# A change to a kernel

A Trainium2 kernel in Tile. Each change is traced through the code before it is run; then its result is given, and at the end why.

## The inputs

From the reference program:

~~~python
kernel_name = 'mk_gnn_preln_d1_gnn_r8_e49cb8'
_drawn_inputs = setup_inputs
def setup_inputs(seed: int=0):
    np.random.seed(seed)
    _w = jnp.asarray
    def _rec_inputs():
        import jax
        import jax.numpy as jnp
        _gk = jax.random.key(seed)
        x = -0.0003713 + 1 * jax.random.normal(jax.random.fold_in(_gk, 1), (6250, 256), jnp.float32)
        src = jax.random.randint(jax.random.fold_in(_gk, 2), (100000,), 0, 6250, jnp.int32)
        dst = jax.random.randint(jax.random.fold_in(_gk, 3), (100000,), 0, 6250, jnp.int32)
        _o = jnp.argsort(dst, stable=True)
        src = src[_o]
        dst = dst[_o]
        return (x, src, dst)
    x, src, dst = _rec_inputs()
    def _L0_gnn_setup():
        import jax, jax.numpy as jnp
        import numpy as np
        N = 6250
        E = 100000
        C = 256
        NOUT = 64
        NL = 4
        def _glorot(key, shape):
            fan_in, fan_out = (shape[-2], shape[-1])
            lim = np.sqrt(6.0 / (fan_in + fan_out)).astype(np.float32)
            return jax.random.uniform(key, shape, jnp.float32, -lim, lim)
        key = jax.random.key(seed)
        ks = jax.random.split(key, 16)
        inp = {'x': jax.random.normal(ks[0], (N, C), jnp.float32), 'src': jax.random.randint(ks[1], (E,), 0, N, jnp.int32), 'dst': jax.random.randint(ks[2], (E,), 0, N, jnp.int32), 'W1s': _glorot(ks[3], (NL - 1, C, C)), 'b1s': jax.random.normal(ks[4], (NL - 1, C), jnp.float32) * 0.01, 'W2s': _glorot(ks[5], (NL - 1, C, C)), 'b2s': jax.random.normal(ks[6], (NL - 1, C), jnp.float32) * 0.01, 'W3s': _glorot(ks[7], (NL - 1, C, C)), 'b3s': jax.random.normal(ks[8], (NL - 1, C), jnp.float32) * 0.01, 'cW1': _glorot(ks[9], (C, C)), 'cb1': jax.random.normal(ks[10], (C,), jnp.float32) * 0.01, 'cW2': _glorot(ks[11], (C, NOUT)), 'cb2': jax.random.normal(ks[12], (NOUT,), jnp.float32) * 0.01, 'cW3': _glorot(ks[13], (NOUT, C)), 'cb3': jax.random.normal(ks[14], (C,), jnp.float32) * 0.01}
        return inp
    _L0_gnn_all = _L0_gnn_setup()
    _L0_gnn_in = {k: v for k, v in _L0_gnn_all.items() if k in ('W1s', 'b1s', 'W2s', 'b2s', 'W3s', 'b3s', 'cW1', 'cb1', 'cW2', 'cb2', 'cW3', 'cb3')}
    del _L0_gnn_all
    return {'x': x, 'src': src, 'dst': dst, 'L0_gnn_W1s': _L0_gnn_in['W1s'], 'L0_gnn_b1s': _L0_gnn_in['b1s'], 'L0_gnn_W2s': _L0_gnn_in['W2s'], 'L0_gnn_b2s': _L0_gnn_in['b2s'], 'L0_gnn_W3s': _L0_gnn_in['W3s'], 'L0_gnn_b3s': _L0_gnn_in['b3s'], 'L0_gnn_cW1': _L0_gnn_in['cW1'], 'L0_gnn_cb1': _L0_gnn_in['cb1'], 'L0_gnn_cW2': _L0_gnn_in['cW2'], 'L0_gnn_cb2': _L0_gnn_in['cb2'], 'L0_gnn_cW3': _L0_gnn_in['cW3'], 'L0_gnn_cb3': _L0_gnn_in['cb3']}
def setup_inputs(seed=0):
    import zlib
    import numpy as np
    out = dict(_drawn_inputs(seed))
    spreads = {}
    factors = {'x': 36.531,
     'L0_gnn_b1s': 64.0,
     'L0_gnn_b2s': 39.015,
     'L0_gnn_b3s': 29.823,
     'L0_gnn_cb1': 200.0,
     'L0_gnn_cb2': 200.0,
     'L0_gnn_cb3': 200.0}
    for name, (base, spread) in spreads.items():
        noise = np.random.default_rng([zlib.crc32(name.encode()), seed]).standard_normal(out[name].shape)
        drawn = base * np.exp(spread * noise) if base else spread * noise
        out[name] = jnp.asarray(drawn.astype(out[name].dtype))
    for name, factor in factors.items():
        out[name] = (out[name] * factor).astype(out[name].dtype)
    return out
~~~

## The kernel

This version passes the check below. Parts that the changes do not touch are left out, as marked.

~~~python
import math
from contextlib import ExitStack
import concourse.bass as bass
import concourse.tile as tile
from concourse import mybir
from concourse.masks import make_identity
from concourse._compat import with_exitstack
F32 = mybir.dt.float32
I32 = mybir.dt.int32
U8 = mybir.dt.uint8
U16 = mybir.dt.uint16
F32R = mybir.dt.float32r
BF16 = mybir.dt.bfloat16
AF = mybir.ActivationFunctionType
OP = mybir.AluOpType
PSUM = bass.MemoryType.PSUM
DRAM = bass.MemoryType.DRAM
P = 128
def reach(edges, nodes, blocks, z=4.0):
    m, f, caps, d = blocks * P, 0.0, [], 0
    up, down = math.log(1.0 / nodes), math.log(1.0 - 1.0 / nodes)
    for d in range(64):
        f = min(1.0, f + math.exp(math.lgamma(edges + 1) - math.lgamma(d + 1)
                                  - math.lgamma(edges - d + 1) + d * up + (edges - d) * down))
# ... lines 25 to 48 left out
):
# ... lines 50 to 56 left out
    NT = -(-N // P)
    LAST = N - (NT - 1) * P
    EC = -(-E // P)
# ... lines 60 to 78 left out
    idx = const.tile([P, NSLOT], I32, name="idx")
    lo = const.tile([P, NSLOT], F32, name="lo")
    off = const.tile([1, NSLOT], I32, name="off")
    slots = dram.tile([P * NSLOT, 1], I32, name="slots")
# ... lines 83 to 104 left out
    def norm_relu(pool):
        for t0, n in groups:
            xt = load_x(pool, t0, n)
            for i in range(n):
# ... lines 109 to 117 left out
                nc.vector.tensor_scalar(h, xt[:, i, :], mv[:, 0:1], rstd[:, 0:1],
                                        op0=OP.subtract, op1=OP.mult)
                nc.scalar.activation(acc3[:, t0 + i, :], h, AF.Relu)
            rows_io(tables[0], t0, n, acc3[:, t0:t0 + n, :], False)
    with tc.tile_pool(name="prep", bufs=1) as prep, tc.tile_pool(
# ... lines 123 to 125 left out
    ) as pps, tc.tile_pool(name="prep_ps1", bufs=1, space=PSUM) as pps1:
        fill = prep.tile([P, NSLOT], I32, name="fill")
# ... lines 128 to 131 left out
        full, rest = divmod(E, EC)
        dst_i = prep.tile([P, EC], I32, name="dst_i")
        nc.vector.memset(dst_i, NT * P)
        src_i = prep.tile([P, EC], I32, name="src_i")
        nc.vector.memset(src_i, N)
        for a, e in ((dst_i, dst), (src_i, src)):
            nc.sync.dma_start(
                out=a[:full, :], in_=e[0:full * EC].rearrange("(p c) -> p c", c=EC)
            )
            if rest:
                nc.sync.dma_start(
                    out=a[full:full + 1, :rest],
                    in_=e[full * EC:E].rearrange("(p c) -> p c", p=1),
                )
        hi_i = prep.tile([P, EC], I32, name="hi_i")
        nc.vector.tensor_scalar(hi_i, dst_i, 7, None, op0=OP.arith_shift_right)
        hi = prep.tile([P, EC], F32, name="hi")
        nc.vector.tensor_copy(hi, hi_i)
        lo_i = prep.tile([P, EC], I32, name="lo_i")
        nc.vector.tensor_scalar(lo_i, dst_i, P - 1, None, op0=OP.bitwise_and)
        packed = prep.tile([P, EC], I32, name="packed")
# ... lines 153 to 156 left out
        ones_row = prep.tile([P, EC], F32, name="ones_row")
        nc.vector.memset(ones_row, 1.0)
        before_i = prep.tile([P, P], I32, name="before_i")
        nc.gpsimd.iota(before_i, pattern=[[1, P]], base=0, channel_multiplier=-1)
        before = prep.tile([P, P], F32, name="before")
        nc.vector.tensor_scalar(before, before_i, 0.0, None, op0=OP.is_gt)
# ... lines 163 to 165 left out
        eq = prep.tile([P, NB, EC], U8, name="eq")
        cnt = prep.tile([P, NB], F32, name="cnt")
        for b in range(NB):
            nc.vector.tensor_scalar(eq[:, b, :], hi, float(b), None, op0=OP.is_equal,
                                    op1=OP.add, accum_out=cnt[:, b:b + 1])
        tot = pps1.tile([P, NB], F32, name="tot")
        nc.tensor.matmul(tot, ones, cnt, start=True, stop=True)
        tiles_i = prep.tile([P, NB], I32, name="tiles_i")
        nc.vector.tensor_scalar(tiles_i, tot, float(P - 1), None, op0=OP.add)
# ... lines 175 to 178 left out
        nc.vector.tensor_tensor_scan(ends, ones_row[:, :NB], tiles, 0.0, op0=OP.mult, op1=OP.add)
        base = prep.tile([P, NB], F32, name="base")
        nc.vector.tensor_sub(base, ends, tiles)
        nc.vector.tensor_scalar(base, base, float(P), -1.0, op0=OP.mult, op1=OP.add)
        prior = pps1.tile([P, NB], F32, name="prior")
        nc.tensor.matmul(prior, before, cnt, start=True, stop=True)
# ... lines 185 to 187 left out
        tt_i = prep.tile([P, 1], I32, name="tt_i")
        nc.vector.tensor_scalar(tt_i[:NB], tot_t[:NB], float(P - 1), None, op0=OP.add)
# ... lines 190 to 197 left out
        nc.vector.tensor_scalar(begun[:NT], iota_t[:NT], first[:NT, 0:1], None, op0=OP.is_ge)
        for s in range(0, NSLOT, 512):
# ... lines 200 to 202 left out
            nc.vector.tensor_scalar(off[:, s:s + w], row[:, :w], -1.0, float(C),
                                    op0=OP.add, op1=OP.mult)
        rank = prep.tile([P, EC], F32, name="rank")
        nc.vector.memset(rank, 0.0)
        for b in range(NB):
            run = pps.tile([P, EC], F32, name="run")
            nc.vector.tensor_tensor_scan(run, ones_row, eq[:, b, :], base[:, b:b + 1],
                                         op0=OP.mult, op1=OP.add)
            nc.vector.copy_predicated(rank, eq[:, b, :], run)
        slot = prep.tile([P, EC], I32, name="slot")
        nc.vector.tensor_copy(slot, rank)
        lane = prep.tile([P, EC], I32, name="lane")
        nc.vector.tensor_scalar(lane, slot, P - 1, None, op0=OP.bitwise_and)
        nc.vector.tensor_scalar(slot, slot, 7, None, op0=OP.arith_shift_right)
        addr = prep.tile([P, EC], I32, name="addr")
        nc.vector.scalar_tensor_tensor(addr, lane, float(NSLOT), slot, op0=OP.mult, op1=OP.add)
        scatters = []
        for c in range(EC):
            st = nc.gpsimd.indirect_dma_start(
                out=slots[:, :],
                out_offset=bass.IndirectOffsetOnAxis(ap=addr[:, c:c + 1], axis=0),
# ... lines 224 to 230 left out
        held = prep.tile([P, NSLOT], I32, name="held")
# ... lines 232 to 239 left out
        held_lo = prep.tile([P, NSLOT], I32, name="held_lo")
# ... lines 241 to 273 left out
    hots = ctx.enter_context(tc.tile_pool(name="hots", bufs=AHEAD + 4))
    ps_e = ctx.enter_context(tc.tile_pool(name="ps_e", bufs=3, space=PSUM))
    ps_m = ctx.enter_context(tc.tile_pool(name="ps_m", bufs=5, space=PSUM))
    def aggregate(table):
        rows, hot, at = {}, {}, {}
        def ready(j):
            rows[j] = gath.tile([P, C], F32, name="rows")
            nc.gpsimd.indirect_dma_start(
                out=rows[j], out_offset=None, in_=table[:, :],
                in_offset=bass.IndirectOffsetOnAxis(ap=idx[:, j:j + 1], axis=0),
# ... lines 284 to 301 left out
    def dense(hin, k, w, b, m, width, name):
# ... lines 303 to 305 left out
        for i in range(mc):
# ... lines 307 to 310 left out
            nc.scalar.activation(ht[:mp, i, :width], ps[:mp, :width], AF.Relu, bias=b[:mp, i:i + 1])
# ... lines 312 to 384 left out
):
# ... lines 386 to 392 left out
    NT = -(-N // P)
    LAST = N - (NT - 1) * P
    GD = 4
    NSUB = 2 * NT
    GSUB = 64 // GD
    TWO = GD // 2
    HW = NT * TWO
    STEP = 64
    assert NT <= STEP and 2 * STEP * TWO <= 256
    W = 512
    AHEAD = 3
    BATCH = 4
    UNITS = 2 * GSUB // BATCH
    EB = -(-E // P)
    NEAR = 11 * P
    EC = 892
    FULL = 112
    SLOTS, KR, PAD = 32, 64, P
    assert NSUB < P and FULL * EC < E <= FULL * EC + EC + 1
    NS = 24
    U = NT - NS
# ... lines 414 to 431 left out
    HIGH = BATCH * GD
# ... lines 433 to 438 left out
    def column(slot):
        kind, b = seq[slot]
        return b - NS if kind == "u" else U + NS - 1 - b
# ... lines 442 to 448 left out
    clT = const.tile([P, 3, GSUB, 2 * BUILT], BF16, name="clT")
    begins = const.tile([P, NS], F32, name="begins")
    place = const.tile([P, 1], F32, name="place")
    idxN = const.tile([P, end_of], I32, name="idxN")
# ... lines 453 to 455 left out
    ids = const.tile([P, NS], I32, name="ids")
# ... lines 457 to 459 left out
    cT, weigh, loT = clT[:, 0], clT[:, 1], clT[:, 2]
# ... lines 461 to 466 left out
    padded = dram.tile([E + KR], I32, name="padded")
    joined = dram.tile([E], I32, name="joined")
# ... lines 469 to 498 left out
    def place_rows(key, ap, b, sb):
# ... lines 500 to 502 left out
        got = nc.gpsimd.indirect_dma_start(
            out=ap, out_offset=bass.IndirectOffsetOnAxis(ap=ids[:, b:b + 1], axis=0),
# ... lines 505 to 566 left out
    def after(ins, reason, what=None):
# ... lines 568 to 575 left out
    def ask(n):
        for _ in range(min(n, len(asks))):
            to, at = asks.pop(0)
            got = nc.gpsimd.indirect_dma_start(
                out=to, out_offset=None, in_=joined.rearrange("(o e) -> o e", o=1),
                in_offset=bass.IndirectOffsetOnAxis(ap=at, axis=1),
            )
            after(got, "edges are asked for a few at a time")
    def look(pool):
        firsts_i = pool.tile([1, EB], I32, name="near_i", bufs=1)
# ... lines 586 to 589 left out
        run = pool.tile([P, EC + 1], I32, name="run", bufs=1)
        nc.gpsimd.memset(run, FAR)
        both = pool.tile([P, EC], I32, name="both", bufs=1)
        nc.gpsimd.memset(both, 0)
        for e, t, m in ((dst, run, EC + 1), (src, both, EC)):
            nc.sync.dma_start(out=t[:FULL, :], in_=bass.AP(tensor=e.tensor, offset=e.offset,
                                                           ap=[[EC, FULL], [1, m]]))
            nc.sync.dma_start(out=t[FULL:FULL + 1, :E - FULL * EC],
                              in_=e[FULL * EC:E].rearrange("(o e) -> o e", o=1))
# ... lines 599 to 604 left out
        edge = pool.tile([P, GSUB + 1], F32, name="edge", bufs=1)
        nc.gpsimd.iota(edge, pattern=[[-GD, GSUB + 1]], base=0, channel_multiplier=0,
# ... lines 607 to 610 left out
        nc.vector.scalar_tensor_tensor(both, run[:, :EC], 13, both, op0=OP.logical_shift_left,
                                       op1=OP.bitwise_or)
        nc.scalar.dma_start(out=joined[0:FULL * EC].rearrange("(p c) -> p c", c=EC),
                            in_=both[:FULL, :])
        nc.scalar.dma_start(out=joined[FULL * EC:E].rearrange("(o e) -> o e", o=1),
                            in_=both[FULL:FULL + 1, :E - FULL * EC])
        half = pool.tile([P, 2], F32, name="half", bufs=1)
        junk = pool.tile([P, NEAR], BF16, name="ws", bufs=1)
        for h in range(2):
            e0, e1 = h * (EB // 2), EB // 2 if h == 0 else EB
            ps = ps_m.tile([P, W], F32, name="ps")
            nc.tensor.matmul(ps[:NSUB, :e1 - e0], ones[0:1, :NSUB], firsts[:, e0:e1],
                             start=True, stop=True)
            nc.vector.tensor_scalar(junk[:NSUB, e0:e1], ps[:NSUB, :e1 - e0], low[:NSUB, 0:1], None,
                                    op0=OP.is_lt, op1=OP.add, accum_out=half[:NSUB, h:h + 1])
        at = pool.tile([P, 1], F32, name="at_f", bufs=1)
        nc.vector.tensor_tensor(at[:NSUB], half[:NSUB, 0:1], half[:NSUB, 1:2], OP.add)
        nc.vector.tensor_scalar(at[:NSUB], at[:NSUB], -1.0, float(P), op0=OP.add, op1=OP.mult)
        nc.vector.tensor_scalar(at[:NSUB], at[:NSUB], 0.0, float(E - NEAR), op0=OP.max, op1=OP.min)
        at_i = pool.tile([P, 1], I32, name="at_i", bufs=1)
        nc.vector.tensor_copy(at_i[:NSUB], at[:NSUB])
        near_i = pool.tile([P, NEAR], I32, name="near_i", bufs=1)
        nc.gpsimd.indirect_dma_start(
            out=near_i[:NSUB, :], out_offset=None, in_=dst.rearrange("(o e) -> o e", o=1),
            in_offset=bass.IndirectOffsetOnAxis(ap=at_i[:NSUB, 0:1], axis=1),
        )
        yield
        nc.gpsimd.iota(place, pattern=[[0, 1]], base=0, channel_multiplier=1,
                       allow_small_or_imprecise_dtypes=True)
        for b in range(NS):
            nc.gpsimd.memset(limit[:, b:b + 1], float(caps[b] if b < max(KS) else SLOTS - 1))
        node = pool.tile([P, GSUB], F32, name="node", bufs=1)
        nc.gpsimd.iota(node, pattern=[[STEP * GD, GSUB]], base=0, channel_multiplier=STEP * 64,
                       allow_small_or_imprecise_dtypes=True)
        yield
        near = pool.tile([P, NEAR], F32, name="near", bufs=1)
        nc.vector.tensor_scalar(near[:NSUB], near_i[:NSUB], low[:NSUB, 0:1], None, op0=OP.subtract)
        less = pool.tile([P, GSUB + 1], F32, name="less", bufs=1)
        junk2 = near_i.bitcast(BF16)[:, :NEAR]
        DV = 11
        for k in range(GSUB + 1 - DV):
            for q in range(2 * k, min(2 * k + 2, DV)):
                nc.vector.tensor_scalar(junk[:NSUB], near[:NSUB], float(GD * q), None,
                                        op0=OP.is_lt, op1=OP.add, accum_out=less[:NSUB, q:q + 1])
            q = DV + k
            nc.scalar.activation(junk2[:NSUB], near[:NSUB], AF.Sign, bias=edge[:NSUB, q:q + 1],
                                 accum_out=less[:NSUB, q:q + 1])
            yield
        nc.vector.tensor_scalar(less[:NSUB, DV:], less[:NSUB, DV:], -0.5, float(NEAR // 2),
                                op0=OP.mult, op1=OP.add)
        first = pool.tile([P, GSUB + 1], F32, name="first", bufs=1)
        nc.vector.tensor_scalar(first[:NSUB], less[:NSUB], at[:NSUB, 0:1], None, op0=OP.add)
        starts = pool.tile([NSUB, GSUB], I32, name="starts", bufs=1)
        nc.vector.tensor_scalar(starts, first[:NSUB, :GSUB], float(E - P), None, op0=OP.min)
        wd = pool.tile([P, GSUB, P], I32, name="wd", bufs=1)
        for q in range(GSUB):
            asks.append((wd[:NSUB, q, :], starts[:, q:q + 1]))
        ask(GSUB // 4)
        ps = ps_m.tile([P, W], F32, name="ps")
        whole = pool.tile([P, P], F32, name="f", bufs=1)
        nc.vector.tensor_copy(whole[:NSUB], first[:NSUB, 0:1].to_broadcast([NSUB, P]))
        nc.tensor.matmul(ps[:, :NS], whole[:NSUB, :], ident[:NSUB, 0:2 * NS:2],
                         start=True, stop=True)
        nc.scalar.copy(begins, ps[:, :NS])
        yield
        H = GSUB // 4
        for q0 in range(0, GSUB, H):
            cut = slice(q0, q0 + H)
            ask(len(asks) - (GSUB - q0 - H))
            r = pool.tile([P, H, P], F32, name="rel", bufs=1)
            f = pool.tile([P, H, P], F32, name="f", bufs=1)
            hi = pool.tile([P, H, P], I32, name="hi", bufs=1)
            nc.vector.tensor_scalar(hi[:NSUB], wd[:NSUB, cut, :], 7, None,
                                    op0=OP.arith_shift_right)
            nc.vector.tensor_tensor(r[:NSUB], hi[:NSUB],
                                    node[:NSUB, cut, None].to_broadcast([NSUB, H, P]), OP.subtract)
            nc.vector.tensor_scalar(hi[:NSUB], wd[:NSUB, cut, :], P - 1, None, op0=OP.bitwise_and)
            nc.scalar.copy(f[:NSUB], hi[:NSUB])
            yield
            for t, o in ((r, cT), (f, loT)):
                for i in range(0, H, 4):
                    ps = ps_m.tile([P, W], F32, name="ps")
                    for k in range(4):
                        nc.tensor.transpose(ps[:, k * NSUB:(k + 1) * NSUB], t[:NSUB, i + k, :],
                                            ident[:NSUB, :NSUB])
                    v = ps[:, :4 * NSUB].rearrange("p (q s) -> p q s", q=4)
                    nc.scalar.copy(o[:, q0 + i:q0 + i + 4, :2 * U], v[:, :, 2 * NS:])
                    if t is r:
# ... lines 699 to 720 stand in the diff
        nc.vector.tensor_scalar(wrong[:NSUB, 2:3], less[:NSUB, GSUB:], float(NEAR), None,
# ... lines 722 to 727 stand in the diff
        nc.vector.tensor_reduce(total, bad[:1, :4], axis=mybir.AxisListType.X, op=OP.add)
        nc.vector.tensor_scalar(good, total, 0.0, None, op0=OP.is_equal)
        yield
    def stored_later(pool):
        zero = pool.tile([P, C], F32, name="b3b", bufs=1)
        nc.gpsimd.memset(zero, 0.0)
        yield
        for t in tables:
            nc.sync.dma_start(out=t[N:N + PAD, :], in_=zero)
        nc.sync.dma_start(out=padded[0:E].rearrange("(o e) -> o e", o=16),
                          in_=src.rearrange("(o e) -> o e", o=16))
        nc.sync.dma_start(out=padded[E:E + KR].rearrange("(o e) -> o e", o=1),
                          in_=src[E - KR:E].rearrange("(o e) -> o e", o=1))
        yield
    def ranking(pool):
        consts = pool.tile([P, 2, P], BF16, name="consts", bufs=1)
        one_b, upon = consts[:, 0], consts[:, 1]
        nc.gpsimd.memset(one_b, 1.0)
        nc.gpsimd.tensor_scalar(upon, colf, place[:, 0:1], -1.0, op0=OP.is_gt, op1=OP.add)
        nc.gpsimd.tensor_copy(what[:, :, 0], place[:, 0:1].to_broadcast([P, NS]))
        nc.gpsimd.tensor_copy(what[:, :, 1], colf[:, :NS])
        one_f = pool.tile([P, 1], F32, name="one_f", bufs=1)
        nc.gpsimd.memset(one_f, 1.0)
        yield
        lag = pool.tile([P, P], F32, name="rel", bufs=1)
        nc.gpsimd.iota(lag, pattern=[[1, P]], base=0, channel_multiplier=-GD,
                       allow_small_or_imprecise_dtypes=True)
        SUB = P // GD
        row = pool.tile([P, 2], F32, name="row", bufs=1)
        nc.vector.memset(row[:, 0:1], 0.0)
        for t in range(1, GD):
            nc.vector.tensor_scalar(row[:, 1:2], place, float(SUB * t), float(P - 1), op0=OP.is_ge,
                                    op1=OP.mult)
            nc.vector.tensor_tensor(row[:, 0:1], row[:, 0:1], row[:, 1:2], OP.add)
        nc.vector.tensor_scalar(row[:, 1:2], row[:, 0:1], 0.0, None, op0=OP.is_gt)
        less_t = pool.tile([P, 2, P], BF16, name="less_t", bufs=1)
        nc.vector.tensor_scalar(less_t[:SUB, 1], lag[:SUB], float(GD - 1), -1.0, op0=OP.is_equal,
                                op1=OP.mult)
        nc.vector.tensor_scalar(lag, lag, row[:, 0:1], None, op0=OP.add)
        this = pool.tile([P, P], F32, name="f", bufs=1)
        nc.vector.tensor_scalar(this, lag, 0.0, None, op0=OP.is_equal)
        nc.vector.tensor_scalar(lag, lag, -1.0, row[:, 1:2], op0=OP.is_equal, op1=OP.mult)
        nc.vector.tensor_tensor(less_t[:, 0], this, lag, OP.subtract)
        yield
        step = pool.tile([P, GD + 1, 2 * NS, GSUB], BF16, name="wd", bufs=1)
        for t in range(GD + 1):
            nc.vector.tensor_scalar(step[:, t], cN, float(STEP * t), None, op0=OP.is_ge)
        yield
        ps = ps_m.tile([P, W], F32, name="ps")
        for t in range(GD + 1):
            for g in range(NS):
                o, c = (SUB * t, g) if t < GD else (0, NS + g)
                nc.tensor.matmul(ps[o:o + SUB, c:c + 1],
                                 step[:, t, 2 * g:2 * g + 2].rearrange("p h q -> p (h q)"),
                                 one_b[:, 0:1], start=True, stop=True)
        yield
        upto = pool.tile([P, 2, NS], BF16, name="upto", bufs=1)
        nc.scalar.copy(upto[:, 0], ps[:, :NS])
        nc.scalar.copy(upto[:SUB, 1], ps[:SUB, NS:2 * NS])
        ps = ps_m.tile([P, W], F32, name="ps")
        nc.tensor.matmul(ps[:, :NS], less_t[:, 0], upto[:, 0], start=True, stop=False)
        nc.tensor.matmul(ps[:, :NS], less_t[:SUB, 1], upto[:SUB, 1], start=False, stop=True)
        yield
        small = pool.tile([P, NS], BF16, name="small", bufs=1)
        nc.scalar.copy(small, ps[:, :NS])
        nc.scalar.copy(what[:, :, 2], ps[:, :NS])
        yield
        D2 = DEG // 2
        deg = pool.tile([P, NS], F32, name="deg", bufs=1)
        nc.vector.tensor_scalar(deg, small, float(DEG - 1), None, op0=OP.min)
        hots = []
        for d in range(2):
            hot = pool.tile([P, D2, NS], BF16, name=("f", "hi")[d], bufs=1)
            nc.vector.tensor_tensor(hot, deg[:, None, :].to_broadcast([P, D2, NS]),
                                    colf[:, d * D2:(d + 1) * D2, None].to_broadcast([P, D2, NS]),
                                    OP.is_equal)
            hots.append(hot)
        ps = ps_m.tile([P, W], F32, name="ps")
        nc.tensor.matmul(ps[:, :NS], upon, small, start=True, stop=False)
        nc.tensor.matmul(ps[:, :NS], one_b, small, start=False, stop=True)
        at = pool.tile([P, NS], I32, name="at_i", bufs=1)
# ... lines 809 to 812 left out
        runs, pss = [], []
# ... lines 814 to 821 left out
        for d in range(2):
            run = pool.tile([P, D2, NS], F32, name=("rel", "near")[d], bufs=1)
            runs.append(run)
            flat = run.rearrange("p d g -> p (d g)")
            nc.vector.tensor_tensor_scan(flat, one_f[:, 0:1].to_broadcast([P, D2 * NS]),
                                         pss[2 * d][:, :D2 * NS], 0.0 if d == 0 else last[:, 0:1],
                                         op0=OP.mult, op1=OP.add)
# ... lines 829 to 831 left out
            nc.vector.tensor_tensor(run, run, hots[d], OP.mult)
# ... lines 833 to 835 left out
        for d in range(2):
            nc.vector.tensor_reduce(rank[:, d], runs[d].rearrange("p d g -> p g d"),
                                    axis=mybir.AxisListType.X, op=OP.add)
        where = pool.tile([P, 2, NS], I32, name="where", bufs=1)
# ... lines 840 to 843 left out
        bits = pool.tile([P, 3, NS], I32, name="bits", bufs=1)
# ... lines 845 to 850 left out
    def normed(pool, ps_t, ps_z):
# ... lines 852 to 869 left out
                stats = pool.tile([P, nc.vector.BN_STATS_DIM], F32, name="stats", bufs=4)
                nc.vector.bn_stats(stats, xs[i // G * G][:, i % G, :])
                got = nc.vector.bn_aggr(mv[:, i, :], stats)
            if s == 2:
                landed[:] = [got.ins.name]
            if (i0 + n) % G == 0 or i0 + n == NT:
                t0 = (i0 + n - 1) // G * G
                std = pool.tile([P, G], F32, name="std", bufs=2)
                m = i0 + n - t0
                nc.scalar.activation(std[:, :m], mv[:, t0:t0 + m, 1], AF.Sqrt, bias=eps)
                stds.append((s, t0, m, std))
        def settle(s):
            while stds and stds[0][0] <= s:
                _, t0, m, std = stds.pop(0)
                nc.vector.reciprocal(rstd[:, t0:t0 + m], std[:, :m])
                nc.vector.scalar_tensor_tensor(shift[:, t0:t0 + m], mv[:, t0:t0 + m, 0], -1.0,
                                               rstd[:, t0:t0 + m], op0=OP.mult, op1=OP.mult)
        def scale(s):
            i0, n = pairs[s]
            h[s] = pool.tile([P, 2, C], F32, name="h", bufs=2)
            for i in range(i0, i0 + n):
                nc.scalar.activation(h[s][:, i - i0, :], xs[i // G * G][:, i % G, :], AF.Relu,
                                     bias=shift[:, i:i + 1], scale=rstd[:, i:i + 1])
        def turn(s):
            n = pairs[s][1]
            hs = h.pop(s)
            pt = ps_t.tile([P, W], F32, name="agg")
            for c in range(KC):
                for i in range(n):
                    nc.tensor.transpose(pt[:, (c * 2 + i) * P:(c * 2 + i + 1) * P],
                                        hs[:, i, c * P:(c + 1) * P], ident)
            ht[s] = pool.tile([P, KC, 2 * P], F32, name="ht", bufs=2)
            nc.scalar.copy(ht[s][:, :, :n * P],
                           pt.rearrange("p (c n) -> p c n", c=KC)[:, :, :n * P])
        def times(s):
            n = pairs[s][1]
            t = ht.pop(s)
            zp[s] = ps_z.tile([P, W], F32, name="bp")
            for i in range(n):
                for c in range(KC):
                    mm = nc.tensor.matmul(zp[s][:, i * C:(i + 1) * C], t[:, c, i * P:(i + 1) * P],
                                          w1[:, c, :], start=(c == 0), stop=(c == KC - 1))
            paced[:] = [mm.ins.name]
        def out(s):
            n = pairs[s][1]
            zs[s] = pool.tile([P, 2, C], F32, name="zs", bufs=5)
            nc.vector.tensor_copy(zs[s][:, :n, :],
                                  zp.pop(s)[:, :n * C].rearrange("p (i c) -> p i c", c=C))
        def high(s):
            i0, n = pairs[s]
            nc.scalar.copy(XY[:, i0:i0 + n, :C], zs[s][:, :n, :])
        def low(s):
            i0, n = pairs[s]
            engine = nc.vector if EASY[0] <= s < EASY[1] else nc.gpsimd
            engine.tensor_tensor(XY[:, i0:i0 + n, C:], zs[s][:, :n, :],
                                    XY[:, i0:i0 + n, :C].bitcast(F32), OP.subtract)
        def keep(s):
            i0, n = pairs[s]
            rows_io(tables[0], i0, n, zs.pop(s), False)
        for t0 in range(0, 2 * G, G):
            load(t0)
        yield
        for s in range(G):
            moments(s)
        settle(G)
        yield
        for t0 in range(2 * G, 4 * G, G):
            load(t0)
        yield
        for s in range(len(pairs) + 5):
            if s % (G // 2) == 0 and s and s * 2 + 3 * G < NT:
                load(s * 2 + 3 * G)
            for lag, f in ((3, out), (4, high), (0, scale), (1, turn), (2, times), (-G, moments),
                           (4, low), (5, keep)):
                if 0 <= s - lag < len(pairs) and (f is not moments or s - lag >= G):
                    f(s - lag)
                if f is turn:
                    yield
# ... lines 948 to 954 stand in the diff
        with tc.tile_pool(name="prep", bufs=2) as prep, tc.tile_pool(
            name="ps_t", bufs=2, space=PSUM
        ) as ps_t, tc.tile_pool(name="ps_z", bufs=2, space=PSUM) as ps_z:
            cN = prep.tile([P, 2 * NS, GSUB], BF16, name="cN", bufs=1)
            looked = look(prep)
            ranked = ranking(prep)
            next(looked)
            rows = normed(prep, ps_t, ps_z)
            next(rows)
            make_identity(nc, ident)
            nc.vector.tensor_copy(ident_r, ident)
            nc.vector.memset(eps, EPS)
            turn_biases, (b1, b2, b3) = load_biases(prep)
            ahead_w = fused(prep, [W3s[l] for l in range(NLAYER)],
                            [W1s[l + 1] for l in range(NLAYER - 1)] + [cW1])
            next(ahead_w)
            next(looked)
            for t, pattern, base in ((cols[:, :U * TWO], [[1, U], [2 * STEP, TWO]], NS),
                                     (cols[:, U * TWO:], [[1, NS], [2 * STEP, TWO]], 0),
                                     (lanes, [[1, P]], 0), (colf, [[1, P]], 0)):
                nc.gpsimd.iota(t, pattern=pattern, base=base, channel_multiplier=0,
                               allow_small_or_imprecise_dtypes=True)
            next(looked)
            next(rows)
            turn_biases()
            next(ranked)
            next(ranked)
            for k in range(2 * NLAYER):
                next(looked)
                next(ahead_w)
                if k == 0:
                    next(rows)
                next(rows)
                next(rows)
            next(looked)
            stores = stored_later(prep)
            for h, _ in enumerate(rows, 4 * NLAYER):
                if h % 2:
                    ask(2)
                if h in LOOK:
                    next(looked)
                if h in RANK:
# ... lines 997 to 1002 stand in the diff
        weights = {}
        def load_weights(l):
            w2 = load_w("w2", W2s[l] if l < NLAYER else cW2, work, nc.sync)
            if l < NLAYER:
                w3 = work.tile([P, KC + 1, C], F32, name="w3")
                nc.sync.dma_start(out=w3.rearrange("p k c -> p (k c)"), in_=w31d[l])
            else:
                w3 = late.tile([2 * NOUT, C], F32, name="cw3", bufs=1)
                for o in (0, NOUT):
                    nc.sync.dma_start(out=w3[o:o + NOUT], in_=cW3)
                row = late.tile([P, C], F32, name="cb3r", bufs=1)
                nc.sync.dma_start(out=row, in_=bass.AP(tensor=cb3.tensor, offset=cb3.offset,
                                                       ap=[[0, P], [1, C]]))
                w3 = (w3, row)
            weights[l] = w2, w3
        batches = []
        for slot in range(BUILT):
            c = column(slot)
            batches += [(slot, 2 * c + half, half, q0) for half in range(2)
                        for q0 in range(0, GSUB, BATCH)]
            if slot == TOP:
                batches.append((slot, None, 1, GSUB - BATCH))
        hot = {}
        pairs = {}
        def pair(hots, k):
            if k < len(batches):
                slot, s, half, q0 = batches[k]
                if s is None:
                    pairs[slot, 2] = hots.tile([P, 3, BATCH, 2], BF16, name="more", bufs=1)
                    nc.vector.tensor_copy(pairs[slot, 2], extra[:, :, :, None].to_broadcast(
                        [P, 3, BATCH, 2]))
                elif q0 == 0:
                    pairs[slot, half] = hots.tile([P, 3, GSUB, 2], BF16, name="pairs", bufs=3)
                    nc.scalar.copy(pairs[slot, half],
                                   clT[:, :, :, s, None].to_broadcast([P, 3, GSUB, 2]))
        def compare(o, values, which, op):
            n, width = o.shape[1], o.shape[2]
            shape = [P, n, width // 2, 2]
            o = o.rearrange("p q (n t) -> p q n t", t=2)
            if values is None:
                values = o
            else:
                values = values.rearrange("p (n t) -> p n t", t=2)[:, None, :, :].to_broadcast(shape)
            nc.vector.tensor_tensor(o, values, which[:, :, None, :].to_broadcast(shape), op)
        def of(k):
            slot, s, half, q0 = batches[k]
            if s is None:
                return pairs[slot, 2], 0, BATCH
            assert q0 % (2 * BATCH) == 0
            return pairs[slot, half], q0, 2 * BATCH
        def low_hot(hots, k):
            if k < len(batches):
                slot, s, half, q0 = batches[k]
                lo = hots.tile([P, BATCH, P], BF16, name="lo", bufs=2)
                codes, o = (pairs[slot, 2], 0) if s is None else (pairs[slot, half], q0)
                compare(lo, lanes, codes[:, 2, o:o + BATCH], OP.is_equal)
                hot[k].append(lo)
        def high_hot(hots, k):
            if k < len(batches):
                codes, o, n = of(k)
                hi = hots.tile([P, 2 * BATCH, HW], BF16, name="hi", bufs=2)
                compare(hi[:, :n], cols, codes[:, 0, o:o + n], OP.is_equal)
                compare(hi[:, :n], None, codes[:, 1, o:o + n], OP.mult)
                for i in range(n // BATCH):
                    hot[k + i] = [hi[:, i * BATCH:(i + 1) * BATCH]]
        own_at = [None]
        def build(hots, ats, ps_b):
            each = GSUB // BATCH
            pair(hots, 0)
            high_hot(hots, 0)
            low_hot(hots, 0)
            step, held = 0, None
            for k, (slot, s, half, q0) in enumerate(batches):
                if half == 0 and q0 == 0:
                    at = own_at[0] = ats.tile([P, NT, P], U8, name="at", bufs=2)
                more = k + 1 < len(batches) and batches[k + 1][1] is None
                sets = [hot.pop(k)] if held is None else [held, hot.pop(k)]
# ... lines 1080 to 1089 left out
                for m in range(BATCH):
                    for i, (hi, lo) in enumerate(sets):
                        mm = nc.tensor.matmul(bp[:, m * HW:(m + 1) * HW], lo[:, m, :], hi[:, m, :],
                                              start=(i == 0), stop=(i == len(sets) - 1))
                passed(SLOW if now[0] < PRE else BUILD * len(sets), mm)
                d = (half * 64 + q0 * GD) // 2
# ... lines 1096 to 1102 left out
                if half and q0 + BATCH == GSUB:
# ... lines 1104 to 1144 left out
        def tick(layer):
            now[0] += 1
            run = [f for t, f in due if t <= now[0]]
            due[:] = [(t, f) for t, f in due if t > now[0]]
            for f in run:
# ... lines 1150 to 1162 left out
        def split(j, m, z):
            nc.scalar.copy(XY[:, j:j + m, :C], z[:, :m, :])
            later(1, lambda: nc.vector.tensor_tensor(XY[:, j:j + m, C:], z[:, :m, :],
                                                     XY[:, j:j + m, :C].bitcast(F32), OP.subtract))
# ... lines 1167 to 1193 left out
        def ask_first():
            assert not lent[0] and not wanted
            b0, n = panels[NLAYER][-1]
            for kind, b in [("s", 0)] + seq[b0:b0 + n]:
                z = first_x[kind, b] = work.tile([P, 1, C], F32, name="back", bufs=BACK)
                if kind == "s":
                    got = nc.gpsimd.indirect_dma_start(
                        out=z[:, 0, :], out_offset=None, in_=x[:, :],
                        in_offset=bass.IndirectOffsetOnAxis(ap=ids[:, b:b + 1], axis=0))
# ... lines 1203 to 1207 left out
        def mlp(l, blocks, h1, hurry, far):
# ... lines 1209 to 1219 left out
            def second(i):
# ... lines 1221 to 1227 left out
                later(soon, lambda: nc.scalar.activation(h2[0][:, i, :w], ps[:, :w], AF.Relu,
                                                         bias=b2[l][:, i:i + 1]))
            front = -(-n // 2)
            def head_second():
# ... lines 1232 to 1240 left out
                def act():
                    for p1, c0, c1 in ((P, 0, n - front), (NOUT, n - front, front)):
                        if c1 > c0:
                            nc.scalar.activation(h2[0][:p1, 0, c0 * P:c1 * P],
                                                 ps[:p1, c0 * P:c1 * P], AF.Relu,
                                                 bias=b2[l][:p1, 0:1])
                later(soon, act)
            def head_rows():
                if hurry:
                    return
                for o, f, m in ((0, 0, front), (NOUT, front, n - front)):
# ... lines 1252 to 1254 left out
                    for i, k, kind, b in runs_of(f, m):
                        if kind == "s":
                            got = nc.gpsimd.indirect_dma_start(
                                out=xt[:, i - f, :], out_offset=None, in_=x[:, :],
                                in_offset=bass.IndirectOffsetOnAxis(ap=ids[:, b:b + 1], axis=0))
# ... lines 1260 to 1365 left out
        class ByNode:
# ... lines 1367 to 1391 left out
            def send(self, upto):
                if self.l == 0:
                    upto = min(upto, self.upto[self.listed - 1])
                while self.sent < min(upto, len(self.order)):
# ... lines 1396 to 1407 left out
                    got = nc.gpsimd.indirect_dma_start(
                        out=t[:, c % 2, :], out_offset=None, in_=tables[self.l][:, :],
                        in_offset=bass.IndirectOffsetOnAxis(ap=at, axis=0),
# ... lines 1411 to 1458 left out
            def finish(self, b, n, g, u):
                def turn():
# ... lines 1461 to 1467 left out
                    if i == 1 or g == n - 1:
# ... lines 1469 to 1471 left out
                        for c in range(KC):
                            nc.scalar.activation(h1[:, c, (g - i) * P:(g + 1) * P],
                                                 self.pt[:, c, :(i + 1) * P], AF.Relu,
# ... lines 1475 to 1483 left out
        def listed(pool, ps_b):
            pieces, G4 = [], NS // 6
            for g0 in range(0, NS, G4):
# ... lines 1487 to 1496 left out
                nc.vector.tensor_tensor(moved, block[:, :, None, :].to_broadcast(shape),
                                        what[:, g0:g0 + G4, :, None].to_broadcast(shape), OP.mult)
# ... lines 1499 to 1510 left out
            nc.vector.scalar_tensor_tensor(begin, got[:, 4], float(P), got[:, 3], op0=OP.mult,
                                           op1=OP.add)
            at = pool.tile([P, NS], I32, name="at")
            nc.vector.scalar_tensor_tensor(at, got[:, 5], float(P * P), begin, op0=OP.mult,
                                           op1=OP.add)
            nc.vector.scalar_tensor_tensor(ids, got[:, 1], float(P), got[:, 0], op0=OP.mult,
                                           op1=OP.add)
            def fetch(to, m, b):
                ins = nc.gpsimd.indirect_dma_start(
                    out=to, out_offset=None, in_=padded.rearrange("(o e) -> o e", o=1),
                    in_offset=bass.IndirectOffsetOnAxis(ap=at[:, b:b + 1], axis=1))
                after(ins, "edges are asked for a few at a time")
            run = pool.tile([P, end_of], I32, name="lane", bufs=2)
            for b0, n in nodes_of[0]:
                for b in range(b0, b0 + n):
                    fetch(run[:, starts_of[b]:starts_of[b] + wide_of[b]], wide_of[b], b)
            yield
            spot = pool.tile([P, 6], F32, name="spot")
            nc.vector.tensor_scalar(spot[:, 0:1], place, float(N), None, op0=OP.add)
            for _ in range(7):
                yield
            for b0, n in nodes_of[0]:
# ... lines 1533 to 1535 left out
                nc.vector.tensor_tensor(some, colf[:, None, :r].to_broadcast(shape),
                                        got[:, 2, b0:b0 + n, None].to_broadcast(shape), OP.is_lt)
                v = run[:, o:o + n * r].rearrange("p (n r) -> p n r", n=n)
                nc.vector.scalar_tensor_tensor(some, v, spot[:, 0:1], some, op0=OP.subtract,
                                               op1=OP.mult)
# ... lines 1541 to 1547 left out
            nc.vector.tensor_scalar(limit[:, NS - 1:], place, float(LONG), float(SLOTS),
                                    op0=OP.is_ge, op1=OP.mult)
            nc.vector.tensor_scalar(limit[:, NS - 1:], limit[:, NS - 1:], float(SLOTS - 1), None,
                                    op0=OP.add)
            nc.vector.tensor_scalar(spot[:, 1:2], place, float(2 * SLOTS), float(2 * STEP),
                                    op0=OP.is_ge, op1=OP.mult)
            nc.vector.memset(spot[:, 4:5], 1.0)
            for j in range(1, GD):
                nc.vector.tensor_scalar(spot[:, 2:3], place, float(j * SLOTS),
                                        255.0 if j % 2 else -255.0, op0=OP.is_ge, op1=OP.mult)
# ... lines 1558 to 1560 left out
            odd = pool.tile([P, NS], F32, name="begin")
            nc.vector.tensor_tensor(odd, got[:, 2], limit, OP.is_gt)
            nc.vector.tensor_reduce(spot[:, 3:4], odd, axis=mybir.AxisListType.X, op=OP.max)
# ... lines 1564 to 1570 left out
            nc.vector.tensor_tensor(good, good, fine, OP.mult)
            yield
            high = list(range(NS - 1, min(KS) - 1, -1))
            run = pool.tile([P, len(high) + 1, SLOTS], I32, name="lane", bufs=2)
            flat = run.rearrange("p b e -> p (b e)")
# ... lines 1576 to 1584 left out
            for b in high:
# ... lines 1586 to 1588 left out
                hi = pool.tile([P, 2 * SLOTS], I32, name="block", bufs=2)
                nc.vector.tensor_scalar(hi[:, :m], edges, 7, None, op0=OP.arith_shift_right)
                both = pool.tile([P, 3, 2 * SLOTS], F32, name="moved", bufs=2)
                far = both[:, 2]
                nc.vector.tensor_scalar(far[:, :m], colf[:, :m], got[:, 2, b:b + 1], 1024.0,
                                        op0=OP.is_ge, op1=OP.mult)
                for e, n, o in cuts:
                    nc.vector.scalar_tensor_tensor(both[:, 1, o:o + n], hi[:, e:e + n], float(-P),
                                                   edges[:, e:e + n], op0=OP.mult, op1=OP.add)
                    nc.vector.tensor_tensor(both[:, 0, o:o + n], hi[:, e:e + n], far[:, e:e + n],
                                            OP.add)
                nc.vector.tensor_copy(both[:, 0, SLOTS - 1:SLOTS], got[:, 1, b:b + 1])
                nc.vector.tensor_copy(both[:, 1, SLOTS - 1:SLOTS], got[:, 0, b:b + 1])
# ... lines 1602 to 1605 left out
                for t in range(2):
                    for q in range(GD):
                        nc.tensor.matmul(ps[q * SLOTS:(q + 1) * SLOTS, t * SLOTS:(t + 1) * SLOTS],
                                         both[:, t, :SLOTS], ident[:, q::GD], start=True, stop=True)
                for t in range(2 if n0 else 0):
                    for q in range(GD):
                        o = 2 * SLOTS + t * BATCH
                        nc.tensor.matmul(ps[q * SLOTS:(q + 1) * SLOTS, o:o + BATCH],
                                         both[:, t, SLOTS:], ident[:, LONG + q::GD], start=True,
# ... lines 1615 to 1619 left out
                nc.vector.tensor_copy(weigh[:, :, c:c + 2],
                                      spot[:, 4:5, None].to_broadcast([P, GSUB, 2]))
# ... lines 1622 to 1654 left out
        def prepare(u):
            while ready[0] < min(u, len(units)):
# ... lines 1657 to 1668 left out
                if isinstance(v, tuple):
# ... lines 1670 to 1677 left out
        def product(l, p, ps_a, beside):
# ... lines 1679 to 1684 left out
            for i, j in enumerate(ORDER):
# ... lines 1686 to 1688 left out
                if beside is not None:
                    next(lists, None)
                prepare(u + 1 + (AHEAD if l == 0 else AHEAD + 2))
                if beside is not None:
                    goal = goals[u - PRE]
                    while built[0] < goal:
                        next(beside)
# ... lines 1696 to 1709 left out
            for c in range(KC):
# ... lines 1711 to 1713 left out
                else:
                    nc.scalar.activation(h1[:, c, :w], agg[c][:, :w], AF.Relu,
# ... lines 1716 to 1732 left out
        with tc.tile_pool(name="hots", bufs=1) as hots, tc.tile_pool(
# ... lines 1734 to 1738 left out
        ) as ps_a, tc.tile_pool(name="ps_b", bufs=2, space=PSUM) as ps_b:
# ... lines 1740 to 1742 left out
            while now[0] < PRE:
                next(beside)
                built[0] += 1
                next(lists, None)
# ... lines 1747 to 1758 left out
            assert next(beside, None) is None and built[0] == total
            assert next(lists, 0) == 0
# ... lines 1761 to 1791 left out
):
    nc = tc.nc
    keep = ctx.enter_context(tc.tile_pool(name="keep", bufs=1))
    good = keep.tile([1, 1], I32, name="good")
    rest = (x, src, dst, W1s, b1s, W2s, b2s, W3s, b3s, cW1, cb1, cW2, cb2, cW3, cb3, out)
    earlier = []
    sorted_edges(tc, good, earlier, *rest)
    done = nc.values_load(good[0:1, 0:1], min_val=0, max_val=1)
    with tc.If(done == 0):
        any_edges(tc, *rest, earlier)
# ... lines 1802 to 1821 left out
~~~

## The check

Each version is built for the chip and then run in the instruction-level simulator with its race detector on. The run must end, and the outputs must be finite and agree with the reference within bounds. A version can fail by a data race, a semaphore race, a deadlock, NaN or inf, wrong values, a read of memory that it has not written, or a refusal by the build. The simulator fills memory that was never written with NaN and refuses most reads of bytes that still belong to an earlier tile. Tile gives a tile its slot at its first write; tiles of one tag take their slots in the order in which the code first writes them, while other ready work may be reordered; a deadlock over slots is found when the kernel is built.

## Change 1, to the kernel above

~~~diff
--- before.py
+++ after.py
@@ -699,22 +699,25 @@
                         nc.scalar.copy(cN[:, :, q0 + i:q0 + i + 4],
                                        v[:, :, :2 * NS].rearrange("p q s -> p s q"))
             yield
-        odd = weigh[:, :, :2 * U]
-        nc.vector.tensor_scalar(odd, cT[:, :, :2 * U], float(2 * STEP), -1.0, op0=OP.is_ge,
+        code, odd = cT[:, :, :2 * U], weigh[:, :, :2 * U]
+        nc.vector.tensor_scalar(odd, code, float(2 * STEP), float(-2 * STEP), op0=OP.is_ge,
                                 op1=OP.mult)
-        for t in range(1, GD, 2):
-            nc.vector.scalar_tensor_tensor(odd, cT[:, :, :2 * U], float(t * STEP), odd,
-                                           op0=OP.is_ge, op1=OP.add)
-        nc.vector.scalar_tensor_tensor(cT[:, :, :2 * U], odd, float(-STEP), cT[:, :, :2 * U],
-                                       op0=OP.mult, op1=OP.add)
-        nc.vector.tensor_scalar(odd, odd, 255.0, 1.0, op0=OP.mult, op1=OP.add)
+        nc.vector.tensor_tensor(code, code, odd, OP.add)
+        upper = pool.tile([P, GSUB, 2 * U], BF16, name="hi", bufs=1)
+        nc.vector.tensor_scalar(upper, odd, -1.0, None, op0=OP.mult)
+        nc.vector.tensor_scalar(odd, code, float(STEP), float(-STEP), op0=OP.is_ge, op1=OP.mult)
+        nc.vector.tensor_tensor(code, code, odd, OP.add)
+        nc.vector.tensor_tensor(code, code, upper, OP.add)
+        nc.vector.tensor_scalar(odd, odd, -255.0 / STEP, 1.0, op0=OP.mult, op1=OP.add)
+        yield
         wrong = pool.tile([P, 4], F32, name="wrong", bufs=1)
-        nc.vector.memset(wrong, 0.0)
+        nc.gpsimd.memset(wrong, 0.0)
         down = pool.tile([P, EC], F32, name="both", bufs=1)
-        nc.vector.tensor_tensor(down, run[:, 1:EC + 1], run[:, :EC], OP.is_lt)
-        nc.vector.tensor_reduce(wrong[:, 0:1], down, axis=mybir.AxisListType.X, op=OP.max)
+        nc.gpsimd.tensor_tensor(down, run[:, 1:EC + 1], run[:, :EC], OP.is_lt)
+        rest = near_i.bitcast(BF16)[:, :EC]
+        nc.scalar.activation(rest, down, AF.Copy, accum_out=wrong[:, 0:1])
         size = pool.tile([P, GSUB], F32, name="size", bufs=1)
-        nc.vector.tensor_tensor(size[:NSUB], less[:NSUB, 1:], less[:NSUB, :GSUB], OP.subtract)
+        nc.gpsimd.tensor_tensor(size[:NSUB], less[:NSUB, 1:], less[:NSUB, :GSUB], OP.subtract)
         nc.vector.tensor_scalar(size[:NSUB], size[:NSUB], float(P), None, op0=OP.is_gt)
         nc.vector.tensor_reduce(wrong[:NSUB, 1:2], size[:NSUB], axis=mybir.AxisListType.X,
                                 op=OP.max)
@@ -722,6 +725,7 @@
                                 op0=OP.is_ge)
         nc.vector.scalar_tensor_tensor(wrong[:NSUB, 2:3], first[:NSUB, GSUB:], float(E),
                                        wrong[:NSUB, 2:3], op0=OP.is_lt, op1=OP.mult)
+        yield
         bad = ps_m.tile([P, W], F32, name="ps")
         nc.tensor.matmul(bad[:1, :4], ones[:, 0:1], wrong, start=True, stop=True)
         total = pool.tile([1, 1], F32, name="total", bufs=1)
@@ -948,7 +952,7 @@
             settle(s + G - 1)
             yield
     sums = ps_g.tile([P, W], F32, name="sums")
-    LOOK = tuple(range(17, 33, 2)) + (45,)
+    LOOK = tuple(range(17, 33, 2)) + (43, 45)
     RANK = tuple(range(33, 42))
     LATER = (14, 24)
     with tc.manual_schedule():
@@ -997,6 +1001,7 @@
                     next(ranked)
                 if h in LATER:
                     next(stores)
+            next(looked)
             assert next(ranked, 0) == 0 and next(looked, 0) == 0 and next(stores, 0) == 0
         work = ctx.enter_context(tc.tile_pool(name="work", bufs=1))
         mat = {}
~~~

### Trace

1. The diff by hunk.
 - Hunk 1a: the `odd`/`cT` fold becomes `code`, `odd`, `upper`. `upper` is a new tile on tag "hi", [P, 16, 50] BF16. A `yield` follows.
 - Hunk 1b: the memset of `wrong`, the compare into `down` and the subtract into `size` move to gpsimd. The max of `down` becomes a ScalarE `AF.Copy` with `accum_out=wrong[:, 0:1]`, and its main output goes to `rest`, a BF16 view of `near_i`.
 - Hunk 2: a `yield` before `bad`.
 - Hunk 3: `LOOK` gains 43.
 - Hunk 4: one more `next(looked)` after the loop.

2. Does the new fold give the same numbers? The old one had odd = [c>=64] - [c>=128] + [c>=192], code = c - 64*odd and weight = 255*odd + 1.
 - New, c = 70: odd = 0, upper = 0; then odd = -64, code = 6, weight = -64*(-255/64) + 1 = 256. Old: 6 and 256.
 - c = 130: odd = -128, code = 2, upper = 128; then odd = 0, code = 130, weight 1. Old: the same.
 - c = 200: code 72, then 8, then 136; weight 256. Old: 136 and 256.
 - c = -5: no comparison holds, so it stays -5 with weight 1 in both.

3. Codes of 256 and more come from edges beyond the sub-block, and BF16 rounds them. c = 256 gives 128, 64, 192; the old one gave 192. For larger c, two more roundings are possible, but the result stays at 192 or above. The printed `cols` bases and strides, with NT = 49 and `2 * STEP` = 128, reach about 128 + 48 = 176. No such code matches, whatever its rounding. In 0..255 every intermediate (128, 64, differences, 256) is an integer that BF16 holds. -255.0/64 = -3.984375 is exact in fp32, which the Trainium skill gives as VectorE's compute type. The values agree.

4. Who writes `odd` and `code` before the reads? `nc.scalar.copy(o[:, q0 + i:q0 + i + 4, :2 * U], ...)` fills cT on all 128 partitions for q = 0..15. `odd` is fully written by its first tensor_scalar. `upper` reads the first `odd` before the second overwrites it, in code order on one engine, with Tile tracking the overlap. The in-place adds use identical access patterns.

5. The generator count. Printed yields of `look`: after the `near_i` fetch, after `node`, six in the k loop (GSUB+1-DV = 6), after `begins`, eight in the q0 loop, one after `good`: 18. The driver's old calls: 1, 1, 1, then 2*NLAYER = 6, 1, then nine from LOOK: 19. The old version passes and a bare `next` past the end raises, so a left-out stretch of `look` must hold one more yield. Then nexts 11..18 (h = 17..31) end the eight q0 yields, and h = 45 runs to `good`.

6. New: 21 yields. h = 43 runs the fold; h = 45 runs `wrong`, `down`, `size`; the added `next(looked)` runs `bad` to `good`. That is 10 + 10 + 1 = 21 calls, after which `next(looked, 0)` returns 0. Does h reach 45? `enumerate(rows, 4 * NLAYER)` starts at 12, and two yields for each of 25 + 5 values of s bring it to about 59. The added call stands before the assert, inside the prep pool. The count closes.

7. Could `upper` on tag "hi" with bufs=1 block? Its size is 16*50*2 = 1600 bytes against H*P*4 = 2048 of the earlier `hi`, so there is no growth. First writes on the tag: the four q0 tiles (h up to 31), ranking's `hots[1]` (h in 33..41), then `upper` (h = 43). The last read of `hots[1]` printed is `tensor_tensor(run, run, hots[d], OP.mult)`. It is followed by the reduces, `where` and `bits`, so it would have to lie after ranking's final yield to come later than h = 41. Ranking has had 2 + 9 = 11 nexts by then, and six yields are printed up to `small`. The remaining yield places are left out. The size of the code after that multiply makes it all but certain that the multiply is done before 43.

8. Does `near_i` still own its bytes at h = 45? Its tag has `firsts_i` and then `near_i`, both in `look`; ranking's `run` for d = 1 uses "near", a different tag. No printed tile takes "near_i" later. `near_i.bitcast(BF16)[:, :EC]` needs 892 of 2816 elements. It is only written, and the earlier `near` and `junk2` uses precede it. Partitions from NSUB up were never written in that tile, but nothing reads them.

9. `down` reads `run`. All 128 rows are memset to FAR, then 112 rows of 893 elements and 96 elements of row 112 are loaded. Row 111 ends at 111*892 + 893 = 99905, below 100000. Rows beyond compare FAR with FAR and give 0. "both" already held `down` in the old code, after `joined` was stored. Is gpsimd legal? All operands are SBUF; GpSimd is barred only from PSUM. The values are node ids up to 6249 and FAR, compared in fp32; FAR's definition is left out, but VectorE computes in fp32 too. Comparisons on gpsimd occur already in `nc.gpsimd.tensor_scalar(upon, ..., op0=OP.is_gt ...)`. The Trainium skill does not list the comparison ops of a GpSimd tensor_tensor.

10. Column 0 of `wrong` changes from a max to a count of descents. Sorted `dst` gives 0. It is nonnegative, and `good` tests only `total == 0.0`, so a count cannot cancel. The accumulator form matches the passing `activation(junk2..., AF.Sign, ..., accum_out=less[...])`, BF16 output included. The skill's ScalarE text says that the accumulator adds fp32 results along the free dim.

11. Orders on `wrong`: gpsimd zeroes all four columns, ScalarE writes column 0, VectorE writes 1:2 and 2:3, TensorE reads everything. These are four engines on one tile, and Tile generates the semaphores from the tile accesses. The same holds for `size`, subtracted on gpsimd and compared in place on VectorE. Every producer precedes its consumer in code order, so the engine queues form no cycle, even under `manual_schedule`.

12. `bad` now takes its "ps" bank after the rows loop. It is written on [:1, :4] and summed from there by the printed reduce. `first` and `less`, read at h = 45, were read at that point before too, so no lifetime there is newly stretched.

13. Weighing: the arithmetic is equal, the call count closes, and each tag's order holds on the printed lines. The riskiest new accesses are the `upper` slot after `hots[1]`, closed by RANK ending at 41 before 43, and the int32 compare on gpsimd, whose legality rests on SBUF operands. The forecast is a pass, the residue being a builder rule for that compare.

Verdict before the run: it passes the check (chance of passing: 82 in 100).

### Result

The version was refused by the build.

~~~text
AssertionError: tensor_tensor on nc.gpsimd: is_lt with in0 dt.int32, in1 dt.int32 and out dt.float32 has no Pool-engine datapath: with a floating-point out the Pool engine runs only pow, or add, subtract and mult on floating-point inputs (neuron-cc: NCC_IBIR766 "the Pool engine only supports pow/add/subtract/mult for float TensorTensor", or NCC_IXCG966 / NCC_IXCG083 when in0 is a 32- or 64-bit integer); use nc.vector.tensor_tensor
  line 1824, in kernel: kernel_body(tc, *args)
  line 1803, in kernel_body: sorted_edges(tc, good, earlier, *rest)
  line 999, in sorted_edges: next(looked)
  line 716, in look: nc.gpsimd.tensor_tensor(down, run[:, 1:EC + 1], run[:, :EC], OP.is_lt)
~~~

## Trying a fix

The build refuses `nc.gpsimd.tensor_tensor(down, run[:, 1:EC + 1], run[:, :EC], OP.is_lt)`: both slices of `run` are int32 and `down` is F32. By the message, a floating-point output on Pool allows only pow, or add, subtract and mult on floating-point inputs. The change moved this line from VectorE to gpsimd. Steps 9 and 13 called it a risk but rested its legality on SBUF operands and on a `tensor_scalar` comparison, which is another instruction. One repair is an engine that takes this compare; a Pool subtract into the F32 `down` would meet the same int32 inputs. VectorE ran exactly this compare before the change. The moved `size` subtract has F32 inputs and output, so it fits the rule and stays on gpsimd, as do the memset and the ScalarE sum.

~~~diff
--- before.py
+++ after.py
@@ -714,5 +714,5 @@
         nc.gpsimd.memset(wrong, 0.0)
         down = pool.tile([P, EC], F32, name="both", bufs=1)
-        nc.gpsimd.tensor_tensor(down, run[:, 1:EC + 1], run[:, :EC], OP.is_lt)
+        nc.vector.tensor_tensor(down, run[:, 1:EC + 1], run[:, :EC], OP.is_lt)
         rest = near_i.bitcast(BF16)[:, :EC]
         nc.scalar.activation(rest, down, AF.Copy, accum_out=wrong[:, 0:1])
~~~

The compare returns to the engine and operand types that passed before, so the refusal goes. `down` keeps its tile and is still written before ScalarE reads it, and Tile derives the wait; no slot or yield count changes. What remains is what the refusal hid: the `AF.Copy` accumulation through the BF16 view of `near_i`, and `upper` on tag "hi", whose ordering rests partly on left-out lines of `ranking`. Both look sound, so a pass is likely. Chance of passing: 88 in 100.

The patched version passed the check.

The pass confirms that `is_lt` on `nc.gpsimd` caused the refusal and shows no second fault; the patched version was not run on a chip. The patch cures the fault for the check and gives up only the compare's place on GpSimd. "as do the memset and the ScalarE sum" holds for the memset: the sum stays on ScalarE. Of steps 9 and 13, only step 13 called the compare a risk, and only step 9 leaned on the `tensor_scalar` comparison. The forecast's slot order for `upper` rested partly on left-out lines. No hunk was tested alone.

## Why change 1 failed

The deciding rule comes from the build's message: a GpSimd tensor_tensor with a floating-point output has only the arithmetic ops named there, and a comparison is not among them. Which memory holds the operands does not settle the case. Before the change the same compare ran on `nc.vector`, the engine that the message recommends, and that placement protected it.

On a chip. The build refuses this version, so no program exists and nothing reaches a chip.

The trace in hindsight. Step 9 went wrong. It asked "Is gpsimd legal?" and answered with memory alone: "All operands are SBUF; GpSimd is barred only from PSUM". It then supported the compare with `nc.gpsimd.tensor_scalar(upon, colf, place[:, 0:1], -1.0, op0=OP.is_gt, op1=OP.add)`, a different instruction with one full tensor input. A tensor_scalar that builds says nothing about a two-tensor compare.

The printed declarations showed the combination to question: `run` I32, `down` F32, `OP.is_lt`. In the starting kernel the printed tensor_tensor that can run on gpsimd is the one in `low`, and it is a subtract.

Step 13 did name "the int32 compare on gpsimd" as a risk and left a builder rule as the residue, but rested its legality on the same SBUF argument.

Step 5's inference of one unseen yield, and the fold arithmetic of steps 2 and 3, are not contradicted: the patched version keeps those lines and passed.

To carry over. When a VectorE tensor_tensor is moved to GpSimd, check the op together with the input and output dtypes: by the message, a float output there allows only pow, or add, subtract and mult on float inputs, so a comparison with a float output must stay on VectorE or be recast. A GpSimd tensor_scalar comparison that builds is no evidence for tensor_tensor.
